# Winograd path reworked: products added straight into the residual rows by the vector engine, with work moved between engines and a new set of Winograd pairs

A Trainium2 kernel in raw Bass, reviewed for correctness before it was run.

## The reference

~~~python
import numpy as np
import jax
import jax.numpy as jnp
def _softmax(x, axis=-1):
    return jax.nn.softmax(x, axis=axis)
def _gelu(x):
    return jax.nn.gelu(x, approximate=True)
def _silu(x):
    return jax.nn.silu(x)
def _sigmoid(x):
    return jax.nn.sigmoid(x)
def _layernorm(x, axis=-1, eps=1e-05):
    m = jnp.mean(x, axis=axis, keepdims=True)
    v = jnp.var(x, axis=axis, keepdims=True)
    return (x - m) / jnp.sqrt(v + eps)
def _scatter_add(tgt, idx, src, axis=0):
    return tgt.at[idx].add(src)
def _segment_sum(src, seg, n):
    return jax.ops.segment_sum(src, seg, n)
kernel_name = 'mk_conv_preact_d1_conv_nchw256_r4_00f009'
def setup_inputs(seed: int=0):
    np.random.seed(seed)
    _w = jnp.asarray
    def _rec_inputs():
        import jax
        import jax.numpy as jnp
        _gk = jax.random.key(seed)
        x = -0.0002091 + 1 * jax.random.normal(jax.random.fold_in(_gk, 1), (32, 64, 56, 56), jnp.float32)
        return x
    x = _rec_inputs()
    def _L0_conv_setup():
        import jax, jax.numpy as jnp
        import numpy as np
        BOUND = 1.0
        key = jax.random.key(seed)
        kx, kw = jax.random.split(key)
        x = jax.random.normal(kx, (32, 64, 56, 56), dtype=jnp.float32)
        fan_in = 64 * 3 * 3
        fan_out = 64 * 3 * 3
        std = 2.0 * np.sqrt(2.0 / (fan_in + fan_out))
        W = jax.random.normal(kw, (64, 64, 3, 3), dtype=jnp.float32) * std
        return {'x': x, 'W': W}
    _L0_conv_all = _L0_conv_setup()
    _L0_conv_in = {k: v for k, v in _L0_conv_all.items() if k in ('W',)}
    del _L0_conv_all
    return {'x': x, 'L0_conv_W': _L0_conv_in['W']}
def reference(x, L0_conv_W):
    import jax
    import jax.numpy as jnp
    def _L0_conv_ref(x, W):
        import jax, jax.numpy as jnp
        import numpy as np
        BOUND = 1.0
        cw = jnp.clip(W, -BOUND, BOUND)
        bw = cw + jax.lax.stop_gradient(jnp.sign(W) - cw)
        out = jax.lax.conv_general_dilated(x, bw, window_strides=(1, 1), padding=((1, 1), (1, 1)), dimension_numbers=('NCHW', 'OIHW', 'NCHW'))
        return out
    def _gn(v, G=32, eps=1e-05):
        B_, C_, H_, W_ = v.shape
        g = v.reshape(B_, G, C_ // G, H_, W_)
        m = jnp.mean(g, axis=(2, 3, 4), keepdims=True)
        s = jnp.var(g, axis=(2, 3, 4), keepdims=True)
        return ((g - m) / jnp.sqrt(s + eps)).reshape(v.shape)
    def _ln_c(v, eps=1e-06):
        m = jnp.mean(v, axis=1, keepdims=True)
        s = jnp.var(v, axis=1, keepdims=True)
        return (v - m) / jnp.sqrt(s + eps)
    def _ln_t(v, eps=1e-05):
        m = jnp.mean(v, axis=-1, keepdims=True)
        s = jnp.var(v, axis=-1, keepdims=True)
        return (v - m) / jnp.sqrt(s + eps)
    def _to_tokens(v):
        B_, C_, H_, W_ = v.shape
        return v.reshape(B_, C_, H_ * W_).transpose(0, 2, 1)
    def _from_tokens(t, like):
        B_, C_, H_, W_ = like.shape
        return t.transpose(0, 2, 1).reshape(B_, C_, H_, W_)
    x = x + _L0_conv_ref(_gn(x), L0_conv_W)
    return x
_drawn_inputs = setup_inputs
def setup_inputs(seed=0):
    import zlib
    import numpy as np
    out = dict(_drawn_inputs(seed))
    spreads = {}
    factors = {}
    for name, (base, spread) in spreads.items():
        noise = np.random.default_rng([zlib.crc32(name.encode()), seed]).standard_normal(out[name].shape)
        drawn = base * np.exp(spread * noise) if base else spread * noise
        out[name] = jnp.asarray(drawn.astype(out[name].dtype))
    for name, factor in factors.items():
        out[name] = (out[name] * factor).astype(out[name].dtype)
    return out
~~~

## The kernel before

This version passed the check below.

~~~python
from contextlib import ExitStack
from dataclasses import dataclass
import concourse.bass as bass
from concourse import mybir
F32 = mybir.dt.float32
F16 = mybir.dt.float16
ALU = mybir.AluOpType
ACT = mybir.ActivationFunctionType
GROUPS = 32
EPS = 1e-5
SCALE = 2.0 ** 9
QUARTER = 0.25 / SCALE ** 2
XRING = 8
HRING = 3
NRING = 2
AHEAD = 4
WARM_UP = 11
KEEP_WARM = 7
WINOGRAD = (2, 5, 8, 11, 14)
LOW, HIGH, ALL = slice(0, 64), slice(64, 128), slice(0, 128)
@dataclass(frozen=True)
class Block:
    pair: int
    unit: int
    bank: int
    away: bool
    first: int
    rows: int
    product: int | None = None
    @property
    def halfway(self):
        return 9 if self.product is None else 3
def conv_preact_kernel(nc: bass.Bass, x: bass.AP, w: bass.AP, out: bass.AP):
    B, C, H, W = x.shape
    CO, _, KH, KW = w.shape
    assert 2 * C == 128 and CO == C and C // GROUPS == 2 and KH == KW == 3 and H == W == 56 and B % 2 == 0
    assert (C // GROUPS) * H * W * SCALE ** 2 < 65504.0 ** 2
    HW = H * W
    TAPS = KH * KW
    BR = 7
    BN = BR * W
    STAT = 448
    NSTAT = HW // STAT
    NP = B // 2
    LAST = NP - 1
    WROW, WROWS = 25, 18
    WPAIRS = WROWS // 2
    WN = WPAIRS * W
    def home_units(k):
        if k == LAST:
            return [[(0, 7), (14, 7)], [(28, 7), (42, 4)], [(50, 3)]]
        if k in WINOGRAD:
            return [[(WROW + WROWS, 7), (WROW + WROWS + 7, 6)], [2, 1], [0, 3]]
        return [[(0, 7), (14, 7)], [(28, 7), (42, 7)]]
    def away_units(k):
        if k == LAST:
            return [[(7, 7), (21, 7)], [(35, 7), (46, 4)], [(53, 3)]]
        if k in WINOGRAD:
            return [[(0, 8), (8, 8)], [(16, 9)]]
        return [[(7, 7), (21, 7)], [(35, 7), (49, 7)]]
    def home_before(k):
        return sum(len(home_units(i)) for i in range(k))
    def away_before(k):
        return sum(len(away_units(i)) for i in range(k))
    def home_blocks_before(k, i=0):
        return (sum(len(u) for j in range(k) for u in home_units(j))
                + sum(len(u) for u in home_units(k)[:i]) if k < NP else sum(len(u) for j in range(k) for u in home_units(j)))
    def away_blocks_before(k, i=0):
        return (sum(len(u) for j in range(k) for u in away_units(j))
                + sum(len(u) for u in away_units(k)[:i]) if k < NP else sum(len(u) for j in range(k) for u in away_units(j)))
    def blocks_of(k, away):
        out = []
        for i, unit in enumerate(away_units(k) if away else home_units(k)):
            u = (away_before(k) if away else home_before(k)) + i
            for j, what in enumerate(unit):
                bank = 2 * (u % 2) + j + (4 if away else 0)
                if isinstance(what, int):
                    out.append(Block(k, u, bank, away, WROW, WROWS, what))
                else:
                    out.append(Block(k, u, bank, away, *what))
        return out
    def by_scalar(k, i):
        return k != LAST and (i == 1 or k in WINOGRAD)
    AWAY = [(k, i) for k in range(NP) for i in range(len(away_units(k)))]
    def moves_before(u):
        return sum(by_scalar(*AWAY[v]) for v in range(u))
    def aways_before(u):
        return sum(0 if by_scalar(k, i) else len(away_units(k)[i]) if k == LAST and i else 1 for k, i in AWAY[:u])
    def winograd_before(k):
        return sum(p < k for p in WINOGRAD)
    def chunks(k):
        if k < 2:
            return [(0, 15), (15, 29), (29, 43), (43, 56)]
        if k in WINOGRAD:
            return [(0, 26), (42, 56)]
        return [(0, 29), (29, 56)]
    def chunks_before(k):
        return sum(len(chunks(i)) for i in range(k))
    SHARED = 8
    PIECES = [(0, 16), (16, 32), (32, 48), (48, 56)]
    NPIECE = len(PIECES)
    with ExitStack() as ctx:
        def sb(name, shape, dt):
            return ctx.enter_context(nc.sbuf_tensor(name, shape, dt))
        def sem(name):
            return ctx.enter_context(nc.semaphore(name))
        xbuf = sb("xbuf", [128, XRING, HW], F32)
        xnorm = sb("xnorm", [128, NRING, HW], F32)
        halves = sb("halves", [128, HRING, 2, HW], F16)
        moved = sb("moved", [128, 2, 2 * 8 * W], F32)
        lines = sb("lines", [128, 4 * WN], F32)
        line_halves = sb("line_halves", [128, 2, 4 * WN], F16)
        sums_norm = sb("sums_norm", [128, WN], F32)
        turns = sb("turns", [128, 2, WN], F32)
        crossings = sb("crossings", [128, 2, WN], F32)
        w_products = sb("w_products", [128, 4, KW, CO], F16)
        w_outer = sb("w_outer", [128, KW, CO], F16)
        w_raw = sb("w_raw", [CO, C * TAPS], F32)
        w_sign = sb("w_sign", [CO, C * TAPS], F16)
        w_taps = sb("w_taps", [128, KH, KW, CO], F16)
        ident = sb("ident", [CO, CO], F16)
        filler = sb("filler", [128, 448], F16)
        stats = sb("stats", [128, 2 * NSTAT, 6], F32)
        own = sb("own", [128, 2], F32)
        var, std, inv, dev, eps, warm = [sb(name, [128, 1], F32)
                                         for name in ("var", "std", "inv", "dev", "eps", "warm")]
        coef = sb("coef", [128, XRING, 3], F32)
        psum = ctx.enter_context(nc.psum_tensor("psum", [128, 8, 512], F32))
        loaded = [[sem(f"loaded{s}_{p}") for p in range(NPIECE)] for s in range(XRING)]
        stored = [sem(f"stored{s}") for s in range(XRING)]
        w_loaded = sem("w_loaded")
        w_signed = sem("w_signed")
        ident_step = sem("ident_step")
        filler_ready = sem("filler_ready")
        eps_ready = sem("eps_ready")
        w_turned = sem("w_turned")
        w_ready = sem("w_ready")
        blocks_ready = sem("blocks_ready")
        coef_step = sem("coef_step")
        var_ready = sem("var_ready")
        std_ready = sem("std_ready")
        coef_ready = sem("coef_ready")
        xnorm_early = sem("xnorm_early")
        hi_early = sem("hi_early")
        lo_early = sem("lo_early")
        xnorm_ready = sem("xnorm_ready")
        hi_ready = sem("hi_ready")
        lo_ready = sem("lo_ready")
        lines_made = sem("lines_made")
        line_hi_ready = sem("line_hi_ready")
        line_lo_ready = sem("line_lo_ready")
        sums_norm_ready = sem("sums_norm_ready")
        sums_lo_ready = sem("sums_lo_ready")
        outer_ready = sem("outer_ready")
        products_ready = sem("products_ready")
        turned = sem("turned")
        crossed = sem("crossed")
        home_conv = sem("home_conv")
        away_conv = sem("away_conv")
        home_done = sem("home_done")
        away_done = sem("away_done")
        move_done = sem("move_done")
        add_done = sem("add_done")
        def at(t, a, b):
            return t[:, a * W:b * W]
        def both(t, k):
            return t[2 * k:2 * k + 2].rearrange("b c h w -> (b c) (h w)")
        block = ctx.enter_context(nc.Block())
        ORDER = sorted(range(TAPS), key=lambda t: (abs(t // KW - 1), abs(t % KW - 1)))
        TAP_ROWS = [1, 0, 2]
        DIFF, STEP, SUM = slice(0, 2 * WN), slice(2 * WN, 3 * WN), slice(3 * WN, 4 * WN)
        def landed(k):
            return 16 * (k // XRING + 1)
        def start_load(eng, k, n):
            a, b = PIECES[n]
            eng.dma_start(at(xbuf[:, k % XRING, :], a, b), at(both(x, k), a, b)).then_inc(loaded[k % XRING][n], 16)
        @block.sync
        def _(sp):
            for k in range(AHEAD):
                for n in range(NPIECE):
                    start_load(sp, k, n)
                if k == 0:
                    sp.dma_start(w_raw[:], w.rearrange("o c h w -> o (c h w)")).then_inc(w_loaded, 16)
            def store(k, a, b):
                sp.dma_start(at(both(out, k), a, b), at(xbuf[:, k % XRING, :], a, b)).then_inc(stored[k % XRING], 16)
            def wait_away(k, i):
                u = away_before(k) + i
                if by_scalar(k, i):
                    sp.wait_ge(add_done, moves_before(u + 1))
                else:
                    sp.wait_ge(away_done, 2 * aways_before(u + 1))
            def store_unit(k, i):
                if k in WINOGRAD:
                    if i == 0:
                        wait_away(k, 0)
                        store(k, 0, 16)
                        sp.wait_ge(home_done, home_before(k) + 1)
                        store(k, WROW + WROWS, H)
                    else:
                        wait_away(k, 1)
                        store(k, 16, WROW)
                        sp.wait_ge(home_done, home_before(k) + 3)
                        store(k, WROW, WROW + WROWS)
                    return
                sp.wait_ge(home_done, home_before(k) + i + 1)
                wait_away(k, i)
                store(k, 28 * i, 28 * i + 14)
                store(k, 28 * i + 14, 28 * i + 28)
            def load_ahead(k, n):
                new = k + AHEAD
                if new < NP:
                    if k in WINOGRAD:
                        sp.wait_ge(away_conv, away_blocks_before(k) + min(n, 3))
                    else:
                        sp.wait_ge(away_conv, away_blocks_before(k) + n)
                    start_load(sp, new, n - 1)
            for k in range(NP):
                if k >= 1:
                    store_unit(k - 1, 1)
                if XRING <= k + AHEAD < NP:
                    sp.wait_ge(stored[(k + AHEAD) % XRING], 64 * ((k + AHEAD) // XRING))
                load_ahead(k, 1)
                load_ahead(k, 2)
                store_unit(k, 0)
                load_ahead(k, 3)
                load_ahead(k, 4)
            for n, (first, rows) in enumerate(((28, 14), (42, 8), (50, 6))):
                sp.wait_ge(home_done, home_before(LAST) + 2 + n)
                sp.wait_ge(away_done, 2 * (aways_before(away_before(LAST) + 1) + 1 + n))
                store(LAST, first, first + rows)
            for k in range(NP - XRING, NP):
                sp.wait_ge(stored[k % XRING], 64 * (k // XRING + 1) + (16 if k == NP - 1 else 0))
        @block.gpsimd
        def _(pool):
            nc.gpsimd.memset(ident[:], 0.0).then_inc(ident_step, 1)
            pool.wait_ge(ident_step, 1)
            nc.gpsimd.affine_select(out=ident[:], in_=ident[:], compare_op=ALU.not_equal, fill=1.0,
                                    base=0, pattern=[[-1, CO]], channel_multiplier=1).then_inc(ident_step, 1)
            def lo(k, c):
                a, b = chunks(k)[c]
                pool.wait_ge(xnorm_ready, chunks_before(k) + c)
                pool.wait_ge(hi_ready, chunks_before(k) + c + 1)
                nc.gpsimd.tensor_tensor(at(halves[:, k % HRING, 1, :], a, b), at(xnorm[:, k % NRING, :], a, b),
                                        at(halves[:, k % HRING, 0, :], a, b), ALU.subtract).then_inc(lo_ready, 1)
            def add_away(k, i):
                u = away_before(k) + i
                m = moves_before(u)
                pool.wait_ge(move_done, 2 * (m + 1))
                slot = xbuf[:, k % XRING, :]
                if k in WINOGRAD:
                    first = away_units(k)[i][0][0]
                    rows = sum(n for _, n in away_units(k)[i])
                    away, part = at(slot, first, first + rows), moved[:, m % 2, 0:rows * W]
                else:
                    away = at(slot, 28 * i, 28 * i + 28).rearrange("p (n m) -> p n m", m=2 * BN)[:, :, BN:]
                    part = moved[:, m % 2, 0:2 * BN].rearrange("p (n m) -> p n m", m=BN)
                nc.gpsimd.tensor_tensor(away, away, part, ALU.add).then_inc(add_done, 1)
            def make_lines(k):
                s = k % XRING
                for n in (1, 2):
                    pool.wait_ge(loaded[s][n], landed(k))
                if winograd_before(k):
                    before = WINOGRAD[winograd_before(k) - 1]
                    pool.wait_ge(home_done, home_before(before) + 2)
                    pool.wait_ge(line_lo_ready, winograd_before(k))
                    pool.wait_ge(sums_norm_ready, winograd_before(k))
                pairs_of_rows = at(xbuf[:, s, :], WROW, WROW + WROWS).rearrange("p (r m) -> p r m", m=2 * W)
                odd, even = pairs_of_rows[:, :, 0:W], pairs_of_rows[:, :, W:]
                nc.gpsimd.tensor_tensor(lines[:, STEP].rearrange("p (r w) -> p r w", w=W), even, odd,
                                        ALU.subtract).then_inc(lines_made, 1)
                nc.gpsimd.tensor_tensor(lines[:, DIFF], at(xbuf[:, s, :], WROW - 1, WROW + WROWS - 1),
                                        at(xbuf[:, s, :], WROW + 1, WROW + WROWS + 1), ALU.subtract).then_inc(lines_made, 1)
                nc.gpsimd.tensor_tensor(lines[:, SUM].rearrange("p (r w) -> p r w", w=W), odd, even,
                                        ALU.add).then_inc(lines_made, 1)
            def lo_sums(k):
                n = winograd_before(k)
                pool.wait_ge(sums_norm_ready, n + 1)
                pool.wait_ge(line_hi_ready, 2 * (n + 1))
                nc.gpsimd.tensor_tensor(line_halves[:, 1, SUM], sums_norm[:], line_halves[:, 0, SUM],
                                        ALU.subtract).then_inc(sums_lo_ready, 1)
            def cross(k):
                n = winograd_before(k)
                pool.wait_ge(turned, n + 1)
                pool.wait_ge(home_done, home_before(k) + 2)
                if n:
                    pool.wait_ge(home_done, home_before(WINOGRAD[n - 1]) + 3)
                nc.gpsimd.tensor_tensor(crossings[:, 0], turns[:, 0], turns[:, 1], ALU.add).then_inc(crossed, 1)
                nc.gpsimd.tensor_tensor(crossings[:, 1], turns[:, 0], turns[:, 1], ALU.subtract).then_inc(crossed, 1)
            def weights_of_products():
                pool.wait_ge(w_ready, KH)
                middle, above, below = (w_taps[:, n] for n in range(KH))
                nc.gpsimd.tensor_tensor(w_outer[:], above, below, ALU.add).then_inc(outer_ready, 1)
                nc.gpsimd.tensor_scalar(w_products[:, 0], above, 1.0 / SCALE, 0.0, ALU.mult, ALU.add).then_inc(products_ready, 1)
                nc.gpsimd.tensor_scalar(w_products[:, 3], below, -1.0 / SCALE, 0.0, ALU.mult, ALU.add).then_inc(products_ready, 1)
                pool.wait_ge(outer_ready, 1)
                nc.gpsimd.tensor_tensor(w_products[:, 1], w_outer[:], middle, ALU.add).then_inc(products_ready, 1)
                nc.gpsimd.tensor_tensor(w_products[:, 2], w_outer[:], middle, ALU.subtract).then_inc(products_ready, 1)
            for k in range(NP):
                if k >= 2:
                    if k - 2 in WINOGRAD:
                        cross(k - 2)
                    add_away(k - 2, 1)
                if k in WINOGRAD:
                    make_lines(k)
                for c in range(len(chunks(k))):
                    if (k, c) != (0, 0):
                        lo(k, c)
                if k in WINOGRAD:
                    lo_sums(k)
                if k - 1 in WINOGRAD:
                    add_away(k - 1, 0)
                if k == 1:
                    weights_of_products()
            if LAST - 1 in WINOGRAD:
                cross(LAST - 1)
            add_away(LAST - 1, 1)
        @block.scalar
        def _(act):
            act.wait_ge(eps_ready, 1)
            nc.scalar.activation(warm[:], eps[:], ACT.Sqrt, bias=eps[:])
            act.wait_ge(w_loaded, 16)
            nc.scalar.sign(w_sign[:], w_raw[:]).then_inc(w_signed, 1)
            def deviation(k):
                act.wait_ge(var_ready, k + 1)
                nc.scalar.activation(std[:], own[:, 1:2], ACT.Sqrt, bias=eps[:], scale=QUARTER).then_inc(std_ready, 1)
            def normalise(k, c):
                a, b = chunks(k)[c]
                s = k % XRING
                nc.scalar.activation(at(xnorm[:, k % NRING, :], a, b), at(xbuf[:, s, :], a, b), ACT.Identity,
                                     bias=coef[:, s, 1:2], scale=coef[:, s, 0:1]).then_inc(xnorm_ready, 1)
            def hi(k, c):
                a, b = chunks(k)[c]
                if (k, c) == (0, 0):
                    b = SHARED
                s = k % XRING
                nc.scalar.activation(at(halves[:, k % HRING, 0, :], a, b), at(xbuf[:, s, :], a, b), ACT.Identity,
                                     bias=coef[:, s, 1:2], scale=coef[:, s, 0:1]).then_inc(hi_ready, 1)
            def move_away(k, i):
                u = away_before(k) + i
                m = moves_before(u)
                bank = 4 + 2 * (u % 2)
                act.wait_ge(away_conv, away_blocks_before(k, i + 1))
                if m >= 2:
                    act.wait_ge(add_done, m - 1)
                unit = away_units(k)[i]
                size = unit[0][1] * W
                for here, there in ((LOW, HIGH), (HIGH, LOW)):
                    nc.scalar.mul(moved[here, m % 2, 0:len(unit) * size].rearrange("p (n m) -> p n m", m=size),
                                  psum[there, bank:bank + len(unit), 0:size], 1.0 / SCALE).then_inc(move_done, 1)
            def line_upper(k):
                n = winograd_before(k)
                s = k % XRING
                act.wait_ge(lines_made, 3 * n + 2)
                if n:
                    act.wait_ge(home_conv, home_blocks_before(WINOGRAD[n - 1], 3))
                nc.scalar.activation(line_halves[:, 0, 0:3 * WN], lines[:, 0:3 * WN], ACT.Identity,
                                     scale=coef[:, s, 0:1]).then_inc(line_hi_ready, 1)
                act.wait_ge(lines_made, 3 * n + 3)
                nc.scalar.activation(line_halves[:, 0, SUM], lines[:, SUM], ACT.Identity,
                                     bias=coef[:, s, 2:3], scale=coef[:, s, 0:1]).then_inc(line_hi_ready, 1)
                if n:
                    act.wait_ge(sums_lo_ready, n)
                nc.scalar.activation(sums_norm[:], lines[:, SUM], ACT.Identity,
                                     bias=coef[:, s, 2:3], scale=coef[:, s, 0:1]).then_inc(sums_norm_ready, 1)
            deviation(0)
            def w_copy(n):
                nc.scalar.copy(w_taps[:, n], psum[:, n, 0:KW * CO].rearrange("p (t o) -> p t o", o=CO)).then_inc(w_ready, 1)
            act.wait_ge(w_turned, 1)
            w_copy(0)
            for k in range(NP):
                if k >= 2:
                    move_away(k - 2, 1)
                act.wait_ge(coef_ready, 3 * (k + 1))
                if k >= HRING:
                    act.wait_ge(home_conv, home_blocks_before(k - HRING + 1))
                    act.wait_ge(away_conv, away_blocks_before(k - HRING + 1))
                if k >= NRING:
                    act.wait_ge(lo_ready, chunks_before(k - NRING + 1) - 1)
                for c in range(len(chunks(k))):
                    hi(k, c)
                    if (k, c) == (0, 0):
                        w_copy(1)
                        w_copy(2)
                    else:
                        normalise(k, c)
                if k in WINOGRAD:
                    line_upper(k)
                if k + 1 < NP:
                    deviation(k + 1)
                if k - 1 in WINOGRAD:
                    move_away(k - 1, 0)
            move_away(LAST - 1, 1)
        @block.vector
        def _(dve):
            nc.vector.memset(eps[:], EPS * QUARTER).then_inc(eps_ready, 1)
            nc.vector.memset(filler[:], 1.0).then_inc(filler_ready, 1)
            def pair_stats(k, some):
                s = k % XRING
                for n in some:
                    if n % 2 == 0:
                        dve.wait_ge(loaded[s][n // 2], landed(k))
                    nc.vector.bn_stats(stats[:, n, :], xbuf[:, s, n * STAT:(n + 1) * STAT]).then_inc(blocks_ready, 1)
            def aggregate(k):
                dve.wait_ge(blocks_ready, NSTAT * (k + 1))
                nc.vector.stream_shuffle(stats[:, NSTAT:2 * NSTAT, :], stats[:, 0:NSTAT, :],
                                         [i ^ 1 for i in range(32)]).then_inc(coef_step, 1)
                dve.wait_ge(coef_step, 4 * k + 1)
                nc.vector.bn_aggr(own[:], stats[:]).then_inc(var_ready, 1)
                dve.wait_ge(var_ready, k + 1)
                nc.vector.tensor_scalar(var[:], own[:, 1:2], QUARTER, EPS * QUARTER,
                                        ALU.mult, ALU.add).then_inc(coef_step, 1)
            def scale(k):
                s = k % XRING
                dve.wait_ge(std_ready, k + 1)
                nc.vector.reciprocal(inv[:], std[:]).then_inc(coef_step, 1)
                dve.wait_ge(coef_step, 4 * k + 3)
                nc.vector.tensor_scalar(dev[:], var[:], inv[:], std[:], ALU.mult, ALU.add).then_inc(coef_step, 1)
                dve.wait_ge(coef_step, 4 * k + 4)
                nc.vector.reciprocal(coef[:, s, 0:1], dev[:]).then_inc(coef_ready, 1)
                dve.wait_ge(coef_ready, 3 * k + 1)
                nc.vector.tensor_scalar(coef[:, s, 1:2], own[:, 0:1], -1.0, coef[:, s, 0:1],
                                        ALU.mult, ALU.mult).then_inc(coef_ready, 1)
                nc.vector.tensor_scalar(coef[:, s, 2:3], own[:, 0:1], -2.0, coef[:, s, 0:1],
                                        ALU.mult, ALU.mult).then_inc(coef_ready, 1)
            def early_chunk():
                a, b = chunks(0)[0]
                dve.wait_ge(coef_ready, 2)
                nc.vector.tensor_scalar(at(halves[:, 0, 0, :], SHARED, b), at(xbuf[:, 0, :], SHARED, b),
                                        coef[:, 0, 0:1], coef[:, 0, 1:2], ALU.mult, ALU.add).then_inc(hi_early, 1)
                nc.vector.tensor_scalar(at(xnorm[:, 0, :], a, b), at(xbuf[:, 0, :], a, b),
                                        coef[:, 0, 0:1], coef[:, 0, 1:2], ALU.mult, ALU.add).then_inc(xnorm_early, 1)
                dve.wait_ge(hi_early, 1)
                dve.wait_ge(hi_ready, 1)
                dve.wait_ge(xnorm_early, 1)
                nc.vector.tensor_tensor(at(halves[:, 0, 1, :], a, b), at(xnorm[:, 0, :], a, b),
                                        at(halves[:, 0, 0, :], a, b), ALU.subtract).then_inc(lo_early, 1)
            def add_rows(k, bank, first, rows):
                part = at(xbuf[:, k % XRING, :], first, first + rows)
                return nc.vector.scalar_tensor_tensor(part, psum[:, bank, 0:rows * W], 1.0 / SCALE, part, ALU.mult, ALU.add)
            def add_home(k, i):
                u = home_before(k) + i
                bank = 2 * (u % 2)
                dve.wait_ge(home_conv, home_blocks_before(k, i + 1))
                if k in WINOGRAD:
                    (first, rows), (second, fewer) = home_units(k)[i]
                    add_rows(k, bank, first, rows)
                    add_rows(k, bank + 1, second, fewer).then_inc(home_done, 1)
                    return
                both_rows = at(xbuf[:, k % XRING, :], 28 * i, 28 * i + 28).rearrange("p (n m) -> p n m", m=2 * BN)[:, :, 0:BN]
                nc.vector.scalar_tensor_tensor(both_rows, psum[:, bank:bank + 2, 0:BN], 1.0 / SCALE, both_rows,
                                               ALU.mult, ALU.add).then_inc(home_done, 1)
            def add_away(k, i):
                u = away_before(k) + i
                bank = 4 + 2 * (u % 2)
                dve.wait_ge(away_conv, away_blocks_before(k, i + 1))
                both_rows = at(xbuf[:, k % XRING, :], 28 * i, 28 * i + 28).rearrange("p (n m) -> p n m", m=2 * BN)[:, :, BN:]
                for here, there in ((LOW, HIGH), (HIGH, LOW)):
                    nc.vector.scalar_tensor_tensor(both_rows[here], psum[there, bank:bank + 2, 0:BN], 1.0 / SCALE,
                                                   both_rows[here], ALU.mult, ALU.add).then_inc(away_done, 1)
            def add_last(n, home, away):
                dve.wait_ge(home_conv, home_blocks_before(LAST, 1) + n + 1)
                add_rows(LAST, home.bank, home.first, home.rows).then_inc(home_done, 1)
                dve.wait_ge(away_conv, away_blocks_before(LAST, 1) + n + 1)
                part = at(xbuf[:, LAST % XRING, :], away.first, away.first + away.rows)
                for here, there in ((LOW, HIGH), (HIGH, LOW)):
                    nc.vector.scalar_tensor_tensor(part[here], psum[there, away.bank, 0:away.rows * W], 1.0 / SCALE,
                                                   part[here], ALU.mult, ALU.add).then_inc(away_done, 1)
            def line_lower(k):
                n = winograd_before(k)
                dve.wait_ge(line_hi_ready, 2 * n + 1)
                if n:
                    dve.wait_ge(home_conv, home_blocks_before(WINOGRAD[n - 1], 3))
                nc.vector.scalar_tensor_tensor(line_halves[:, 1, 0:3 * WN], lines[:, 0:3 * WN], coef[:, k % XRING, 0:1],
                                               line_halves[:, 0, 0:3 * WN], ALU.mult, ALU.subtract).then_inc(line_lo_ready, 1)
            def turn(k):
                u = home_before(k) + 1
                bank = 2 * (u % 2)
                n = winograd_before(k)
                if n:
                    dve.wait_ge(crossed, 2 * n)
                dve.wait_ge(home_conv, home_blocks_before(k, 1) + 1)
                dve.wait_ge(lines_made, 3 * (n + 1))
                nc.vector.scalar_tensor_tensor(turns[:, 1], psum[:, bank, 0:WN], 1.0 / SCALE, lines[:, STEP],
                                               ALU.mult, ALU.subtract).then_inc(turned, 1)
                dve.wait_ge(home_conv, home_blocks_before(k, 1) + 2)
                nc.vector.scalar_tensor_tensor(turns[:, 0], psum[:, bank + 1, 0:WN], 1.0 / SCALE, lines[:, SUM],
                                               ALU.mult, ALU.add).then_inc(home_done, 1)
            def finish(k):
                u = home_before(k) + 2
                bank = 2 * (u % 2)
                n = winograd_before(k)
                pairs_of_rows = at(xbuf[:, k % XRING, :], WROW, WROW + WROWS).rearrange("p (r m) -> p r m", m=2 * W)
                dve.wait_ge(crossed, 2 * (n + 1))
                dve.wait_ge(home_conv, home_blocks_before(k, 3))
                for j in range(2):
                    row = nc.vector.scalar_tensor_tensor(
                        pairs_of_rows[:, :, j * W:(j + 1) * W], crossings[:, j].rearrange("p (r w) -> p r w", w=W), 0.5,
                        psum[:, bank + j, 0:WN].rearrange("p (r w) -> p r w", w=W), ALU.mult, ALU.add)
                row.then_inc(home_done, 1)
            for k in range(2):
                pair_stats(k, range(NSTAT))
                aggregate(k)
                scale(k)
                if k == 0:
                    early_chunk()
            for k in range(NP):
                if 1 <= k < NP - 1:
                    scale(k + 1)
                if k >= 1 and k - 1 not in WINOGRAD:
                    add_home(k - 1, 1)
                if 1 <= k < NP - 2:
                    pair_stats(k + 2, range(4))
                if k - 1 in WINOGRAD:
                    finish(k - 1)
                if 1 <= k < NP - 2:
                    pair_stats(k + 2, range(4, NSTAT))
                add_home(k, 0)
                if k not in WINOGRAD:
                    add_away(k, 0)
                if k == 0:
                    pair_stats(2, range(NSTAT))
                if k < NP - 2:
                    aggregate(k + 2)
                if k + 1 in WINOGRAD:
                    line_lower(k + 1)
                if k in WINOGRAD:
                    turn(k)
            for n, (home, away) in enumerate(zip(blocks_of(LAST, False)[2:], blocks_of(LAST, True)[2:])):
                add_last(n, home, away)
        @block.tensor
        def _(pe):
            def warm(rounds):
                for _ in range(rounds):
                    for n, (lanes, cols) in enumerate(((LOW, LOW), (HIGH, HIGH), (LOW, HIGH), (HIGH, LOW))):
                        pe.matmul(psum[cols, 3 + 4 * (n // 2), 0:448], filler[lanes, 0:CO], filler[lanes, :],
                                  start=True, stop=True)
            pe.wait_ge(loaded[0][0], 16)
            pe.wait_ge(filler_ready, 1)
            warm(WARM_UP)
            pe.wait_ge(ident_step, 2)
            pe.wait_ge(w_signed, 1)
            turned = w_sign[:].rearrange("o (c t) -> o t c", t=TAPS)
            for n, ky in enumerate(TAP_ROWS):
                for kx in range(KW):
                    for lanes in (LOW, HIGH):
                        mm = pe.matmul(psum[lanes, n, kx * CO:(kx + 1) * CO],
                                       turned[:, ky * KW + kx, :], ident[:], start=True, stop=True)
            mm.then_inc(w_turned, 1)
            warm(KEEP_WARM)
            def wait_bank(b):
                if b.unit < 2:
                    return
                if not b.away:
                    pe.wait_ge(home_done, b.unit - 1)
                elif by_scalar(*AWAY[b.unit - 2]):
                    pe.wait_ge(move_done, 2 * moves_before(b.unit - 1))
                else:
                    pe.wait_ge(away_done, 2 * aways_before(b.unit - 1))
            def last_chunk(b):
                k = b.pair
                return next(n for n, (a, z) in enumerate(chunks(k)) if min(b.first + b.rows, H - 1) < z)
            def wait_upper(b):
                k = b.pair
                if b.product is None:
                    pe.wait_ge(hi_ready, chunks_before(k) + last_chunk(b) + 1)
                    if (k, last_chunk(b)) == (0, 0):
                        pe.wait_ge(hi_early, 1)
                else:
                    pe.wait_ge(products_ready, 4)
                    pe.wait_ge(line_hi_ready, 2 * winograd_before(k) + (2 if b.product == 1 else 1))
            def wait_lower(b):
                k = b.pair
                if b.product == 1:
                    pe.wait_ge(sums_lo_ready, winograd_before(k) + 1)
                elif b.product is not None:
                    pe.wait_ge(line_lo_ready, winograd_before(k) + 1)
                elif (k, last_chunk(b)) == (0, 0):
                    pe.wait_ge(lo_early, 1)
                else:
                    pe.wait_ge(lo_ready, chunks_before(k) + last_chunk(b))
            def step(b, n):
                half, m = divmod(n, b.halfway)
                if n == 0:
                    wait_bank(b)
                    wait_upper(b)
                    if b == blocks_of(0, False)[0]:
                        pe.wait_ge(w_ready, 1)
                if (n, b) == (KW, blocks_of(0, False)[0]):
                    pe.wait_ge(w_ready, KH)
                if n == b.halfway:
                    wait_lower(b)
                first_step, last_step = n == 0, n == 2 * b.halfway - 1
                for lanes, cols in ((LOW, HIGH), (HIGH, LOW)) if b.away else ((LOW, LOW), (HIGH, HIGH)):
                    if b.product is None:
                        t = ORDER[m]
                        dy, dx = t // KW - 1, t % KW - 1
                        r0, r1 = max(b.first, -dy), min(b.first + b.rows, H - dy)
                        outs = psum[cols, b.bank, (r0 - b.first) * W:(r1 - b.first) * W].rearrange("p (h w) -> p h w", w=W)
                        ins = at(halves[lanes, b.pair % HRING, half, :], r0 + dy, r1 + dy).rearrange("p (h w) -> p h w", w=W)
                        weights = w_taps[lanes, TAP_ROWS.index(dy + 1), dx + 1, :]
                    else:
                        dx = (0, -1, 1)[m]
                        outs = psum[cols, b.bank, 0:WN].rearrange("p (h w) -> p h w", w=W)
                        if b.product in (0, 3):
                            both_rows = line_halves[lanes, half, DIFF].rearrange("p (h m) -> p h m", m=2 * W)
                            ins = both_rows[:, :, 0:W] if b.product == 0 else both_rows[:, :, W:]
                        else:
                            ins = line_halves[lanes, half, STEP if b.product == 2 else SUM].rearrange("p (h w) -> p h w", w=W)
                        weights = w_products[lanes, b.product, dx + 1, :]
                    left, right = max(0, -dx), min(W, W - dx)
                    mm = pe.matmul(outs[:, :, left:right], weights, ins[:, :, left + dx:right + dx],
                                   start=first_step, stop=last_step)
                if last_step:
                    mm.then_inc(away_conv if b.away else home_conv, 1)
            def columns(b):
                return b.rows * W if b.product is None else WN
            for k in range(NP):
                home, away = blocks_of(k, False), blocks_of(k, True)
                home_time = away_time = 0
                h = a = home_step = away_step = 0
                while h < len(home) or a < len(away):
                    if h < len(home) and (a == len(away) or home_time <= away_time):
                        step(home[h], home_step)
                        home_time += columns(home[h])
                        h, home_step = (h, home_step + 1) if home_step + 1 < 2 * home[h].halfway else (h + 1, 0)
                    else:
                        step(away[a], away_step)
                        away_time += columns(away[a])
                        a, away_step = (a, away_step + 1) if away_step + 1 < 2 * away[a].halfway else (a + 1, 0)
_INS = ["x", "L0_conv_W"]
def kernel(**inputs):
    import numpy as _np
    import concourse.bacc as _bacc
    from concourse import mybir as _mybir
    from concourse.bass_utils import run_bass_kernel_spmd as _run
    nc = _bacc.Bacc("TRN2", target_bir_lowering=False, num_devices=1)
    arrays, args = {}, []
    for name in _INS:
        a = _np.ascontiguousarray(inputs[name])
        arrays[f"in_{name}_dram"] = a
        args.append(nc.dram_tensor(f"in_{name}_dram", a.shape, _mybir.dt.from_np(a.dtype), kind="ExternalInput").ap())
    shape = tuple(inputs["x"].shape)
    args.append(nc.dram_tensor("out_0_dram", shape, _mybir.dt.float32, kind="ExternalOutput").ap())
    conv_preact_kernel(nc, *args)
    r = _run(nc, [arrays], core_ids=[0])
    return r.results[0]["out_0_dram"]
~~~

## The change

The change removes the `turns` and `crossings` buffers and the Pool crossing step. The four Winograd products are added from PSUM directly into the residual rows of `xbuf`, with the factors 0.5 and `1/SCALE` folded into the add. The second away unit of a Winograd pair moves from Scalar plus Pool to Vector, and `make_lines` runs one pair earlier. Product 0 reuses the plain taps, so `w_products` shrinks to three, and the Winograd pairs become 3, 6, 9, 12 and 14.

~~~diff
--- before.py
+++ after.py
@@ -15,9 +15,9 @@
 NRING = 2
 AHEAD = 4
 WARM_UP = 11
 KEEP_WARM = 7
-WINOGRAD = (2, 5, 8, 11, 14)
+WINOGRAD = (3, 6, 9, 12, 14)
 LOW, HIGH, ALL = slice(0, 64), slice(64, 128), slice(0, 128)
 @dataclass(frozen=True)
 class Block:
     pair: int
@@ -79,9 +79,9 @@
                 else:
                     out.append(Block(k, u, bank, away, *what))
         return out
     def by_scalar(k, i):
-        return k != LAST and (i == 1 or k in WINOGRAD)
+        return k != LAST and i == (0 if k in WINOGRAD else 1)
     AWAY = [(k, i) for k in range(NP) for i in range(len(away_units(k)))]
     def moves_before(u):
         return sum(by_scalar(*AWAY[v]) for v in range(u))
     def aways_before(u):
@@ -110,11 +110,9 @@
         moved = sb("moved", [128, 2, 2 * 8 * W], F32)
         lines = sb("lines", [128, 4 * WN], F32)
         line_halves = sb("line_halves", [128, 2, 4 * WN], F16)
         sums_norm = sb("sums_norm", [128, WN], F32)
-        turns = sb("turns", [128, 2, WN], F32)
-        crossings = sb("crossings", [128, 2, WN], F32)
-        w_products = sb("w_products", [128, 4, KW, CO], F16)
+        w_products = sb("w_products", [128, 3, KW, CO], F16)
         w_outer = sb("w_outer", [128, KW, CO], F16)
         w_raw = sb("w_raw", [CO, C * TAPS], F32)
         w_sign = sb("w_sign", [CO, C * TAPS], F16)
         w_taps = sb("w_taps", [128, KH, KW, CO], F16)
@@ -152,10 +150,8 @@
         sums_norm_ready = sem("sums_norm_ready")
         sums_lo_ready = sem("sums_lo_ready")
         outer_ready = sem("outer_ready")
         products_ready = sem("products_ready")
-        turned = sem("turned")
-        crossed = sem("crossed")
         home_conv = sem("home_conv")
         away_conv = sem("away_conv")
         home_done = sem("home_done")
         away_done = sem("away_done")
@@ -259,10 +255,8 @@
                 s = k % XRING
                 for n in (1, 2):
                     pool.wait_ge(loaded[s][n], landed(k))
                 if winograd_before(k):
-                    before = WINOGRAD[winograd_before(k) - 1]
-                    pool.wait_ge(home_done, home_before(before) + 2)
                     pool.wait_ge(line_lo_ready, winograd_before(k))
                     pool.wait_ge(sums_norm_ready, winograd_before(k))
                 pairs_of_rows = at(xbuf[:, s, :], WROW, WROW + WROWS).rearrange("p (r m) -> p r m", m=2 * W)
                 odd, even = pairs_of_rows[:, :, 0:W], pairs_of_rows[:, :, W:]
@@ -275,46 +269,35 @@
             def lo_sums(k):
                 n = winograd_before(k)
                 pool.wait_ge(sums_norm_ready, n + 1)
                 pool.wait_ge(line_hi_ready, 2 * (n + 1))
+                pool.wait_ge(line_lo_ready, n + 1)
                 nc.gpsimd.tensor_tensor(line_halves[:, 1, SUM], sums_norm[:], line_halves[:, 0, SUM],
                                         ALU.subtract).then_inc(sums_lo_ready, 1)
-            def cross(k):
-                n = winograd_before(k)
-                pool.wait_ge(turned, n + 1)
-                pool.wait_ge(home_done, home_before(k) + 2)
-                if n:
-                    pool.wait_ge(home_done, home_before(WINOGRAD[n - 1]) + 3)
-                nc.gpsimd.tensor_tensor(crossings[:, 0], turns[:, 0], turns[:, 1], ALU.add).then_inc(crossed, 1)
-                nc.gpsimd.tensor_tensor(crossings[:, 1], turns[:, 0], turns[:, 1], ALU.subtract).then_inc(crossed, 1)
             def weights_of_products():
                 pool.wait_ge(w_ready, KH)
                 middle, above, below = (w_taps[:, n] for n in range(KH))
                 nc.gpsimd.tensor_tensor(w_outer[:], above, below, ALU.add).then_inc(outer_ready, 1)
-                nc.gpsimd.tensor_scalar(w_products[:, 0], above, 1.0 / SCALE, 0.0, ALU.mult, ALU.add).then_inc(products_ready, 1)
-                nc.gpsimd.tensor_scalar(w_products[:, 3], below, -1.0 / SCALE, 0.0, ALU.mult, ALU.add).then_inc(products_ready, 1)
+                nc.gpsimd.tensor_scalar(w_products[:, 2], below, -1.0, 0.0, ALU.mult, ALU.add).then_inc(products_ready, 1)
                 pool.wait_ge(outer_ready, 1)
-                nc.gpsimd.tensor_tensor(w_products[:, 1], w_outer[:], middle, ALU.add).then_inc(products_ready, 1)
-                nc.gpsimd.tensor_tensor(w_products[:, 2], w_outer[:], middle, ALU.subtract).then_inc(products_ready, 1)
+                nc.gpsimd.tensor_tensor(w_products[:, 0], w_outer[:], middle, ALU.add).then_inc(products_ready, 1)
+                nc.gpsimd.tensor_tensor(w_products[:, 1], w_outer[:], middle, ALU.subtract).then_inc(products_ready, 1)
             for k in range(NP):
-                if k >= 2:
-                    if k - 2 in WINOGRAD:
-                        cross(k - 2)
+                if k >= 2 and k - 2 not in WINOGRAD:
                     add_away(k - 2, 1)
-                if k in WINOGRAD:
-                    make_lines(k)
                 for c in range(len(chunks(k))):
                     if (k, c) != (0, 0):
                         lo(k, c)
+                if k == 0:
+                    weights_of_products()
+                if k + 1 in WINOGRAD:
+                    make_lines(k + 1)
                 if k in WINOGRAD:
                     lo_sums(k)
                 if k - 1 in WINOGRAD:
                     add_away(k - 1, 0)
-                if k == 1:
-                    weights_of_products()
-            if LAST - 1 in WINOGRAD:
-                cross(LAST - 1)
-            add_away(LAST - 1, 1)
+            if LAST - 1 not in WINOGRAD:
+                add_away(LAST - 1, 1)
         @block.scalar
         def _(act):
             act.wait_ge(eps_ready, 1)
             nc.scalar.activation(warm[:], eps[:], ACT.Sqrt, bias=eps[:])
@@ -367,9 +350,9 @@
                 nc.scalar.copy(w_taps[:, n], psum[:, n, 0:KW * CO].rearrange("p (t o) -> p t o", o=CO)).then_inc(w_ready, 1)
             act.wait_ge(w_turned, 1)
             w_copy(0)
             for k in range(NP):
-                if k >= 2:
+                if k >= 2 and k - 2 not in WINOGRAD:
                     move_away(k - 2, 1)
                 act.wait_ge(coef_ready, 3 * (k + 1))
                 if k >= HRING:
                     act.wait_ge(home_conv, home_blocks_before(k - HRING + 1))
@@ -388,9 +371,10 @@
                 if k + 1 < NP:
                     deviation(k + 1)
                 if k - 1 in WINOGRAD:
                     move_away(k - 1, 0)
-            move_away(LAST - 1, 1)
+            if LAST - 1 not in WINOGRAD:
+                move_away(LAST - 1, 1)
         @block.vector
         def _(dve):
             nc.vector.memset(eps[:], EPS * QUARTER).then_inc(eps_ready, 1)
             nc.vector.memset(filler[:], 1.0).then_inc(filler_ready, 1)
@@ -452,12 +436,17 @@
             def add_away(k, i):
                 u = away_before(k) + i
                 bank = 4 + 2 * (u % 2)
                 dve.wait_ge(away_conv, away_blocks_before(k, i + 1))
-                both_rows = at(xbuf[:, k % XRING, :], 28 * i, 28 * i + 28).rearrange("p (n m) -> p n m", m=2 * BN)[:, :, BN:]
+                if k in WINOGRAD:
+                    first, rows = away_units(k)[i][0]
+                    part, made = at(xbuf[:, k % XRING, :], first, first + rows), psum[:, bank, 0:rows * W]
+                else:
+                    part = at(xbuf[:, k % XRING, :], 28 * i, 28 * i + 28).rearrange("p (n m) -> p n m", m=2 * BN)[:, :, BN:]
+                    made = psum[:, bank:bank + 2, 0:BN]
                 for here, there in ((LOW, HIGH), (HIGH, LOW)):
-                    nc.vector.scalar_tensor_tensor(both_rows[here], psum[there, bank:bank + 2, 0:BN], 1.0 / SCALE,
-                                                   both_rows[here], ALU.mult, ALU.add).then_inc(away_done, 1)
+                    nc.vector.scalar_tensor_tensor(part[here], made[there], 1.0 / SCALE,
+                                                   part[here], ALU.mult, ALU.add).then_inc(away_done, 1)
             def add_last(n, home, away):
                 dve.wait_ge(home_conv, home_blocks_before(LAST, 1) + n + 1)
                 add_rows(LAST, home.bank, home.first, home.rows).then_inc(home_done, 1)
                 dve.wait_ge(away_conv, away_blocks_before(LAST, 1) + n + 1)
@@ -471,33 +460,29 @@
                 if n:
                     dve.wait_ge(home_conv, home_blocks_before(WINOGRAD[n - 1], 3))
                 nc.vector.scalar_tensor_tensor(line_halves[:, 1, 0:3 * WN], lines[:, 0:3 * WN], coef[:, k % XRING, 0:1],
                                                line_halves[:, 0, 0:3 * WN], ALU.mult, ALU.subtract).then_inc(line_lo_ready, 1)
-            def turn(k):
-                u = home_before(k) + 1
-                bank = 2 * (u % 2)
-                n = winograd_before(k)
-                if n:
-                    dve.wait_ge(crossed, 2 * n)
+            def rows_of(k):
+                return at(xbuf[:, k % XRING, :], WROW, WROW + WROWS).rearrange("p (r j w) -> p j r w", j=2, w=W)
+            def add_step(k):
+                bank = 2 * ((home_before(k) + 1) % 2)
                 dve.wait_ge(home_conv, home_blocks_before(k, 1) + 1)
-                dve.wait_ge(lines_made, 3 * (n + 1))
-                nc.vector.scalar_tensor_tensor(turns[:, 1], psum[:, bank, 0:WN], 1.0 / SCALE, lines[:, STEP],
-                                               ALU.mult, ALU.subtract).then_inc(turned, 1)
+                for j, half in enumerate((0.5, -0.5)):
+                    part = rows_of(k)[:, j]
+                    nc.vector.scalar_tensor_tensor(part, psum[:, bank, 0:WN].rearrange("p (r w) -> p r w", w=W),
+                                                   half / SCALE, part, ALU.mult, ALU.add)
+            def add_sum(k):
+                bank = 2 * ((home_before(k) + 1) % 2) + 1
                 dve.wait_ge(home_conv, home_blocks_before(k, 1) + 2)
-                nc.vector.scalar_tensor_tensor(turns[:, 0], psum[:, bank + 1, 0:WN], 1.0 / SCALE, lines[:, SUM],
-                                               ALU.mult, ALU.add).then_inc(home_done, 1)
-            def finish(k):
-                u = home_before(k) + 2
-                bank = 2 * (u % 2)
-                n = winograd_before(k)
-                pairs_of_rows = at(xbuf[:, k % XRING, :], WROW, WROW + WROWS).rearrange("p (r m) -> p r m", m=2 * W)
-                dve.wait_ge(crossed, 2 * (n + 1))
+                part = rows_of(k)
+                made = psum[:, bank, 0:WN].rearrange("p (r w) -> p r w", w=W).unsqueeze(1).broadcast_to([128, 2, WPAIRS, W])
+                nc.vector.scalar_tensor_tensor(part, made, 0.5 / SCALE, part, ALU.mult, ALU.add).then_inc(home_done, 1)
+            def add_outer(k):
+                bank = 2 * ((home_before(k) + 2) % 2)
                 dve.wait_ge(home_conv, home_blocks_before(k, 3))
-                for j in range(2):
-                    row = nc.vector.scalar_tensor_tensor(
-                        pairs_of_rows[:, :, j * W:(j + 1) * W], crossings[:, j].rearrange("p (r w) -> p r w", w=W), 0.5,
-                        psum[:, bank + j, 0:WN].rearrange("p (r w) -> p r w", w=W), ALU.mult, ALU.add)
-                row.then_inc(home_done, 1)
+                part = rows_of(k)
+                made = psum[:, bank:bank + 2, 0:WN].rearrange("p j (r w) -> p j r w", w=W)
+                nc.vector.scalar_tensor_tensor(part, made, 1.0 / SCALE, part, ALU.mult, ALU.add).then_inc(home_done, 1)
             for k in range(2):
                 pair_stats(k, range(NSTAT))
                 aggregate(k)
                 scale(k)
@@ -507,14 +492,13 @@
                 if 1 <= k < NP - 1:
                     scale(k + 1)
                 if k >= 1 and k - 1 not in WINOGRAD:
                     add_home(k - 1, 1)
+                if k - 1 in WINOGRAD:
+                    add_outer(k - 1)
+                    add_away(k - 1, 1)
                 if 1 <= k < NP - 2:
-                    pair_stats(k + 2, range(4))
-                if k - 1 in WINOGRAD:
-                    finish(k - 1)
-                if 1 <= k < NP - 2:
-                    pair_stats(k + 2, range(4, NSTAT))
+                    pair_stats(k + 2, range(NSTAT))
                 add_home(k, 0)
                 if k not in WINOGRAD:
                     add_away(k, 0)
                 if k == 0:
@@ -523,9 +507,10 @@
                     aggregate(k + 2)
                 if k + 1 in WINOGRAD:
                     line_lower(k + 1)
                 if k in WINOGRAD:
-                    turn(k)
+                    add_step(k)
+                    add_sum(k)
             for n, (home, away) in enumerate(zip(blocks_of(LAST, False)[2:], blocks_of(LAST, True)[2:])):
                 add_last(n, home, away)
         @block.tensor
         def _(pe):
@@ -565,9 +550,9 @@
                     pe.wait_ge(hi_ready, chunks_before(k) + last_chunk(b) + 1)
                     if (k, last_chunk(b)) == (0, 0):
                         pe.wait_ge(hi_early, 1)
                 else:
-                    pe.wait_ge(products_ready, 4)
+                    pe.wait_ge(products_ready, 3)
                     pe.wait_ge(line_hi_ready, 2 * winograd_before(k) + (2 if b.product == 1 else 1))
             def wait_lower(b):
                 k = b.pair
                 if b.product == 1:
@@ -605,9 +590,12 @@
                             both_rows = line_halves[lanes, half, DIFF].rearrange("p (h m) -> p h m", m=2 * W)
                             ins = both_rows[:, :, 0:W] if b.product == 0 else both_rows[:, :, W:]
                         else:
                             ins = line_halves[lanes, half, STEP if b.product == 2 else SUM].rearrange("p (h w) -> p h w", w=W)
-                        weights = w_products[lanes, b.product, dx + 1, :]
+                        if b.product == 0:
+                            weights = w_taps[lanes, TAP_ROWS.index(0), dx + 1, :]
+                        else:
+                            weights = w_products[lanes, b.product - 1, dx + 1, :]
                     left, right = max(0, -dx), min(W, W - dx)
                     mm = pe.matmul(outs[:, :, left:right], weights, ins[:, :, left + dx:right + dx],
                                    start=first_step, stop=last_step)
                 if last_step:
~~~

## The check

The check is the build for the chip, then a run in the instruction-level simulator with its race detector on. The run must end, and the outputs must be finite and agree with the reference within bounds. The ways it can end:

A. it passes
B. a data race: two accesses to the same memory (SBUF, PSUM or DRAM) that nothing orders, a PSUM bank conflict among them
C. a semaphore race: a wait that different increments can meet, or an increment or clear that is not ordered with a wait and can change what the wait sees
D. deadlock or hang: instructions wait on each other for ever, whether the build finds the cycle, the simulator stops, or the run times out
E. NaN or inf turns up in an output or on the way
F. wrong values: finite, but they differ from the reference by more than the check allows
G. a read of memory that was never written or still holds another tile's data, or an access out of bounds
H. the build refuses the kernel: no space, an operand or instruction that the hardware rules do not allow, or a check of the builder such as low-precision accumulation
I. the chip stops the program with an error

## The review, before the run

**Algebra: safe.** With d0..d3 as rows 24+2r to 27+2r, DIFF gives d0-d2 and d1-d3, STEP gives d2-d1, and SUM gives d1+d2. `add_step` adds ±0.5 of product 2, `add_sum` adds 0.5 of product 1 to both rows, and `add_outer` adds products 0 and 3. `w_products[:, 2]` is `-below`, read at `b.product - 1` for product 3. Product 0 uses `TAP_ROWS.index(0)` = 1, the upper tap. Each product now carries one factor SCALE, and each add divides by it.

**Counts: safe.**
- `products_ready` gets three increments and PE waits for 3.
- `home_done` rises in unit order: `add_home(k,0)`, `add_sum(k)`, then `add_outer(k)` in the next trip.
- `away_done` gets two increments per Vector `add_away`. `add_away(k-1,1)` precedes `add_away(k,0)`, as `aways_before` assumes.
- Scalar moves and Pool adds both follow AWAY order, for example (11,1), (12,0), (13,1), (14,0). The tails skip pair 14 unit 1.
- Stores remain four per Winograd pair and five for the last.

**Deadlock: none found.** `line_lower(k)` in Vector trip k-1 needs Scalar trip k, which needs `scale(k)` and `aggregate(k+1)`; both come earlier in that Vector trip. `make_lines(k)` in Pool trip k-1 needs loads issued in SP trip k-4, or before the SP trips for k=3. The new `line_lo_ready` wait in `lo_sums` is met by Vector trip k-1.

**Buffers reused: safe.**
- `lines` no longer feeds `turn`, so waiting for `line_lo_ready` and `sums_norm_ready` covers its readers.
- `line_halves` is rewritten only after `home_conv` of the previous Winograd pair.
- SUM reads rows 25-42, which `add_step` overwrites. The `lines_made` wait went with `turn`, but `lo(k,1)` follows SUM on Pool, and PE waits for `lo_ready` before the earlier home blocks. This relies on in-order completion, as the unsignalled first `add_rows` already does.
- Row 43 is read by DIFF before `line_lower`, hence before `add_home(k,0)`.

**PSUM: safe.** Unit 2 reuses unit 0's banks after `home_done >= home_before(k)+1`. The next pair's first unit waits for `add_sum`. Away unit 1 uses bank 6 alone, with 504 columns.

**Least trusted: the in-place chain on Vector.** `add_step(k)` writes all 18 rows 25-42 of `xbuf` with two `scalar_tensor_tensor` instructions and no `then_inc`. `add_sum(k)` comes next, and its `part = rows_of(k)` reads and rewrites the same bytes. The only wait between them is `dve.wait_ge(home_conv, home_blocks_before(k, 1) + 2)`. PE raises that count after product 1, which does not depend on `add_step`.

The old code never had this shape: `turn` wrote `turns`, Pool crossed them, and `finish` only wrote the rows. Elsewhere, each Vector read of a recent Vector result is ordered by a semaphore: `blocks_ready`, `coef_step`, `var_ready`, `coef_ready`, `hi_early`, `xnorm_early`. The Trainium skill's "VectorE: DVE Perf Modes" page says that the drain between two Vector instructions does not make a read-after-write safe without a semaphore. A race detector should object at the first Winograd pair, k=3.

`add_outer(k)` reads rows written by `add_sum(k)`. For k up to 12, `scale(k+2)` lies between them and waits on `coef_step` of a later Vector instruction, which covers it. For k=14, trip 15 has no `scale`. Product 3 only requires `home_done` of unit 0, so that pair is unordered too.

**Second doubt: operand shape.** `add_sum` and `add_outer` pass `[128, 2, 9, 56]` to `scalar_tensor_tensor`, with free strides 56, 112 and 1 that do not merge. Every earlier use had at most two free dimensions. "DVE: scalar operands, raw-bit mode, write accounting and state across instructions" in the Trainium skill notes that the layout with three 3-D patterns has no immediate, and this instruction needs one. The build could refuse it.

Chances: A 14%, B 49%, C 2%, D 4%, E 1%, F 3%, G 1%, H 25%, I 1%.

Forecast: B

## The result

The version was refused by the build.

~~~text
AssertionError: scalar_tensor_tensor: in1 lowers to [[25088, 128], [56, 2], [112, 9], [1, 56]], which has 3 free dimensions of more than one element; the compiler back end takes at most two besides the partition dimension (contiguous dimensions merge: slice or rearrange the operand so that they do, or issue one scalar_tensor_tensor per outer index) (the compiler back end: "ScalarTensorTensor instruction requires 2D or 3D inputs")
  line 632, in kernel: conv_preact_kernel(nc, *args)
  line 377, in conv_preact_kernel: @block.vector
  line 512, in _: add_sum(k)
  line 478, in add_sum: nc.vector.scalar_tensor_tensor(part, made, 0.5 / SCALE, part, ALU.mult, ALU.add).then_inc(home_done, 1)
~~~

## The repair

A later version passed the same check. Against the failing version:

~~~diff
--- before.py
+++ after.py
@@ -151,6 +151,7 @@
         sums_lo_ready = sem("sums_lo_ready")
         outer_ready = sem("outer_ready")
         products_ready = sem("products_ready")
+        product_added = sem("product_added")
         home_conv = sem("home_conv")
         away_conv = sem("away_conv")
         home_done = sem("home_done")
@@ -461,27 +462,28 @@
                     dve.wait_ge(home_conv, home_blocks_before(WINOGRAD[n - 1], 3))
                 nc.vector.scalar_tensor_tensor(line_halves[:, 1, 0:3 * WN], lines[:, 0:3 * WN], coef[:, k % XRING, 0:1],
                                                line_halves[:, 0, 0:3 * WN], ALU.mult, ALU.subtract).then_inc(line_lo_ready, 1)
-            def rows_of(k):
-                return at(xbuf[:, k % XRING, :], WROW, WROW + WROWS).rearrange("p (r j w) -> p j r w", j=2, w=W)
-            def add_step(k):
+            def add_product(k, row, bank, factor):
+                part = at(xbuf[:, k % XRING, :], WROW, WROW + WROWS).rearrange("p (r m) -> p r m", m=2 * W)[:, :, row * W:(row + 1) * W]
+                made = psum[:, bank, 0:WN].rearrange("p (r w) -> p r w", w=W)
+                return nc.vector.scalar_tensor_tensor(part, made, factor / SCALE, part, ALU.mult, ALU.add)
+            def add_inner(k):
                 bank = 2 * ((home_before(k) + 1) % 2)
+                n = winograd_before(k)
                 dve.wait_ge(home_conv, home_blocks_before(k, 1) + 1)
-                for j, half in enumerate((0.5, -0.5)):
-                    part = rows_of(k)[:, j]
-                    nc.vector.scalar_tensor_tensor(part, psum[:, bank, 0:WN].rearrange("p (r w) -> p r w", w=W),
-                                                   half / SCALE, part, ALU.mult, ALU.add)
-            def add_sum(k):
-                bank = 2 * ((home_before(k) + 1) % 2) + 1
+                add_product(k, 0, bank, 0.5).then_inc(product_added, 1)
+                add_product(k, 1, bank, -0.5).then_inc(product_added, 1)
                 dve.wait_ge(home_conv, home_blocks_before(k, 1) + 2)
-                part = rows_of(k)
-                made = psum[:, bank, 0:WN].rearrange("p (r w) -> p r w", w=W).unsqueeze(1).broadcast_to([128, 2, WPAIRS, W])
-                nc.vector.scalar_tensor_tensor(part, made, 0.5 / SCALE, part, ALU.mult, ALU.add).then_inc(home_done, 1)
+                dve.wait_ge(product_added, 3 * n + 1)
+                add_product(k, 0, bank + 1, 0.5).then_inc(product_added, 1)
+                dve.wait_ge(product_added, 3 * n + 2)
+                add_product(k, 1, bank + 1, 0.5).then_inc(home_done, 1)
             def add_outer(k):
                 bank = 2 * ((home_before(k) + 2) % 2)
                 dve.wait_ge(home_conv, home_blocks_before(k, 3))
-                part = rows_of(k)
-                made = psum[:, bank:bank + 2, 0:WN].rearrange("p j (r w) -> p j r w", w=W)
-                nc.vector.scalar_tensor_tensor(part, made, 1.0 / SCALE, part, ALU.mult, ALU.add).then_inc(home_done, 1)
+                dve.wait_ge(product_added, 3 * (winograd_before(k) + 1))
+                add_product(k, 0, bank, 1.0)
+                dve.wait_ge(home_done, home_before(k) + 2)
+                add_product(k, 1, bank + 1, 1.0).then_inc(home_done, 1)
             for k in range(2):
                 pair_stats(k, range(NSTAT))
                 aggregate(k)
@@ -508,8 +510,7 @@
                 if k + 1 in WINOGRAD:
                     line_lower(k + 1)
                 if k in WINOGRAD:
-                    add_step(k)
-                    add_sum(k)
+                    add_inner(k)
             for n, (home, away) in enumerate(zip(blocks_of(LAST, False)[2:], blocks_of(LAST, True)[2:])):
                 add_last(n, home, away)
         @block.tensor
~~~

## Which parts matter

Each of these was run through the same check:

- only the part of the repair at lines 154 to 154 (from `home_conv = sem("home_conv")`) of the failing version: was refused by the build, as before

## Why

**The fault.** It lies in the shape of an operand. The failing version views the Winograd rows with this line:

`return at(xbuf[:, k % XRING, :], WROW, WROW + WROWS).rearrange("p (r j w) -> p j r w", j=2, w=W)`

Rows 25 to 42 are contiguous in a partition, 18 × 56 = 1008 elements. Moving `j` in front of `r` gives `j` step 56 count 2, `r` step 112 count 9, and `w` step 1 count 56. Two neighbouring dimensions merge only if the outer step equals the inner step times the inner count. For `j` over `r` that would be 112 × 9 = 1008, and the step is 56. For `r` over `w` it would be 56, and the step is 112. Nothing merges.

This is the pattern the tool prints: `[[25088, 128], [56, 2], [112, 9], [1, 56]]`. The partition step is `XRING` × `HW` = 8 × 3136 = 25088. `scalar_tensor_tensor` may have two free dimensions, and this operand has three.

**Where the build stops.** The Vector program is traced in code order. Trips 0, 1 and 2 call neither `add_step` nor `add_sum`. In trip 3 `add_step(3)` is accepted, because `rows_of(k)[:, j]` fixes `j` and leaves `[112, 9]` and `[1, 56]`. `add_sum(3)` passes the whole view as `part`, which is both the output and in1, and the assertion names in1. The other input, `made`, has steps 0, 56 and 1. Its last two merge to 504 contiguous elements, so it fits.

`add_outer` passes the same `part`. It is first called in trip 4, which the trace never reached. By the same arithmetic it would be refused too (not run).

Reordering alone does not help. With `r` outermost `part` merges completely, but the broadcast becomes steps 56, 0 and 1, and the two-bank operand of `add_outer` becomes 56, 512 and 1. Each again has three free dimensions.

**What the repair does.** The cure is `add_product`, which slices one row of each pair:

`.rearrange("p (r m) -> p r m", m=2 * W)[:, :, row * W:(row + 1) * W]`

That leaves `[112, 9]` and `[1, 56]`, and `made` comes from one bank. `add_inner` and `add_outer` call it for one row at a time, so each operation over both rows becomes two instructions. This is one of the remedies the message itself lists. It removes the cause and does not merely silence the check. Folding `add_step` into `add_inner` leaves that step's operands as they were.

**What has nothing to do with the refusal.** `product_added` and its waits do not alter any operand. The run with only the line `product_added = sem("product_added")` was refused as before, so that declaration alone cures nothing. That run did not include the waits.

The waits give the in-place chain an order. Each Winograd pair raises `product_added` three times. The second product waits for `3 * n + 1` and `3 * n + 2`, and the outer products wait for 3 × (n + 1) and for `home_done` at `home_before(k) + 2`.

**Not settled.** The failing version never reached the simulator. No run shows whether its unsignalled chain would have been reported as a race, nor whether the slicing passes without the waits (not run).

## On a chip

No program was produced, so nothing could run on a chip; the limit is the compiler back end's as the tool message quotes it, and nothing shown says what the silicon would do with such an operand. The unordered chain that the repair also closes is a separate matter: the Trainium skill's "VectorE: DVE Perf Modes" page reports stale reads measured on trn2 between consecutive Vector instructions with no semaphore, but no run here tested this chain.

## The review in hindsight

The review named the cause but chose another letter. Its second doubt points at `add_sum` and `add_outer`, gives "free strides 56, 112 and 1 that do not merge", and adds that "The build could refuse it." That is the tool's message in substance, yet H got 25% against 49% for B.

The step that went wrong was the ranking. "A race detector should object at the first Winograd pair, k=3" takes for granted that a program gets as far as the simulator. The question was what fails first, and the build comes before any race detector.

The review's own observation that "Every earlier use had at most two free dimensions" deserved more weight. In the previous version `finish` issued one `scalar_tensor_tensor` per `j`, with its output at `[112, 9]` and `[1, 56]` and inputs that merge. The new `add_step` also loops over `j`. Of the new Winograd adds, only `add_sum` and `add_outer` take both rows at once.

Its supporting reason, a layout without an immediate, was indirect and does not state the limit that the tool enforced.

The race itself remains unshown. The repair adds waits on exactly that chain, but no run isolates them.

## What to carry to other kernels

When several instructions are fused into one by a permuted, broadcast or multi-bank view, write out the [step, count] pairs of every operand, merge the contiguous ones, and count what is left. `scalar_tensor_tensor` takes at most two free dimensions besides the partition dimension, and a permutation can break the merge of a range that is contiguous in memory. If both a build refusal and a race are suspected, the build decides first. The repair of one may have to come with an ordering for the other, since the drain between consecutive Vector instructions does not make a read-after-write safe.
